# A change to a kernel

A Trainium2 kernel in raw Bass. Each change is traced through the code before it is run; then its result is given, and at the end why.

## The inputs

From the reference program:

~~~python
kernel_name = 'mk_dlrm_tower_d1_rec_r8_2b36f3'
~~~

The reference program's inputs, by name, type and shape:

~~~text
dense_ctx: float32 [2048, 16]
ids: int32 [2048, 16]
tbl_0: float32 [1250, 256]
tbl_1: float32 [12500, 256]
tbl_2: float32 [1000, 256]
tbl_3: float32 [12500, 256]
tbl_4: float32 [1250, 256]
tbl_5: float32 [1250, 256]
tbl_6: float32 [12500, 256]
tbl_7: float32 [12500, 256]
tbl_8: float32 [1000, 256]
tbl_9: float32 [12500, 256]
tbl_10: float32 [1250, 256]
tbl_11: float32 [12500, 256]
tbl_12: float32 [1250, 256]
tbl_13: float32 [12500, 256]
tbl_14: float32 [1000, 256]
tbl_15: float32 [1000, 256]
W_top1: float32 [64, 512]
b_top1: float32 [512]
W_top2: float32 [512, 256]
b_top2: float32 [256]
W_top3: float32 [256, 1]
L0_rec_Ws: float32 [3, 16, 256]
L0_rec_bs: float32 [3, 16]
~~~

## The kernel

This version passes the check below.

~~~python
from contextlib import ExitStack
import numpy as np
import concourse.bass as bass
from concourse import mybir
FP32 = mybir.dt.float32
INT32 = mybir.dt.int32
UINT32 = mybir.dt.uint32
ALU = mybir.AluOpType
ACT = mybir.ActivationFunctionType
AX = mybir.AxisListType
VOCABS = [1250, 12500, 1000, 12500, 1250, 1250, 12500, 12500, 1000, 12500, 1250, 12500, 1250, 12500, 1000, 1000]
P = 128
BATCH = 2048
F = 16
E = 256
EC = E // P
ROWS = P // F
TILES = BATCH // ROWS
PAIR = 2
STEPS = TILES // PAIR
GROUPS = BATCH // P
PER = STEPS // GROUPS
TILES_G = PAIR * PER
BLOCKS = PAIR * EC * ROWS
WRAP = F + F // 2
SHIFTS = F // 2
PAIRS = SHIFTS * F + F // 2
SUM_COLS = PAIR * PAIRS
J = 4
R = P // J
G4 = F // 4
DENSE = 16
HID1, HID2 = 512, 256
H1, H2 = HID1 // P, HID2 // P
EMB_RING = 8
EMB_T_RING = 16
PRODS_RING = 3
PT_RING = 2
LEAD = 3
FIRST_ROWS = 4 * PAIR
TURNS = 2
HALF_F = F // TURNS
PROJ, Z0_FIN, TURN_P, Z0_DIAG, Z0_SUM = 11, 9, 12, 9, 10
Z_BUILD = 16
ROUNDS = (12, 16)
FOLD = (14, 19)
REDUCE = (16, 20)
RELU_ADD = 19
Z_T, HIDDEN1, HIDDEN2, OUTPUT = 21, 23, (25, 28), 31
POOL_THREE = (0, 2, 4, 6)
def vector_blocks(k):
    return BLOCKS - (3 if k % PER in POOL_THREE and k >= PER else 2)
LAST, PREV = GROUPS - 1, GROUPS - 2
ROUND_AT = {PER * g + ROUNDS[k] + q: (k, g, q) for g in range(GROUPS) for k in range(2) for q in range(TURNS)
            if PER * g + ROUNDS[k] + q < STEPS}
END_ROUNDS = [(0, LAST, 0), (1, PREV, 0), (0, LAST, 1), (1, PREV, 1), (1, LAST, 0), (1, LAST, 1)]
ROUND_NO = {of: n for n, of in enumerate([ROUND_AT[s] for s in sorted(ROUND_AT)] + END_ROUNDS)}
SIDE_ORDER = sorted([(PER * g + at, what, g) for g in range(GROUPS) for what, at in
                     (("z0", Z0_SUM), ("z_t", Z_T), ("h2a", HIDDEN2[0]), ("h2b", HIDDEN2[1]), ("y", OUTPUT))])
SIDE_AT = {s: (what, g) for s, what, g in SIDE_ORDER}
CAT = 3 * F + DENSE
Z_AT = (DENSE, DENSE + F, DENSE + 2 * F)
PROJ_BANK, FOLD_BANK, H1_BANK = 0, (0, 1), 2
def group_at(slot, offset):
    g, rest = divmod(slot - offset, PER)
    return g if rest == 0 and 0 <= g < GROUPS else None
def at_least(eng, sem, value):
    if value > 0:
        eng.wait_ge(sem, value)
def build(nc, tables, ids_t, ident, w_cols, biases, bias_fo, bias_cat, w_proj, own_field, row_mask,
          sample_mask, fold_sel, dense_b, w_top1, b_cols1, w_top2, b_cols2, w_top3, y_out):
    ctx = ExitStack()
    with ctx:
        def sb(name, shape, dt=FP32):
            return ctx.enter_context(nc.sbuf_tensor(name, shape, dt))
        def ps(name, shape):
            return ctx.enter_context(nc.psum_tensor(name, shape, FP32))
        def sem(name):
            return ctx.enter_context(nc.semaphore(name))
        emb = sb("emb", [P, EMB_RING, PAIR * E])
        emb_t = sb("emb_t", [P, EMB_T_RING, BLOCKS * WRAP])
        prods = sb("prods", [P, PRODS_RING, BLOCKS * PAIRS])
        relu0 = sb("relu0", [P, 2, PAIR, PAIRS - F])
        own0 = sb("own0", [P, 2, TILES_G, F + 1])
        z0_rows = sb("z0_rows", [P, 2, TILES_G])
        z0_diag = sb("z0_diag", [P, P])
        z_cat = sb("z_cat", [P, GROUPS, CAT + R - F])
        z_sum = sb("z_sum", [P, 2, R])
        z_wide = sb("z_wide", [P, 2, G4, R * 4])
        proj_b = sb("proj_b", [P, PT_RING, F * 2 * F])
        relu_k = sb("relu_k", [P, 2, TURNS, J, F * R])
        ids_sb = sb("ids_sb", [P, TILES + 2], INT32)
        rows_sb = sb("rows_sb", [P, TILES], INT32)
        ident_sb = sb("ident_sb", [P, P])
        w_sb = sb("w_sb", [P, EC, 2, 2 * F])
        wp_sb = sb("wp_sb", [P, EC, 2 * F])
        bias_sb = sb("bias_sb", [P, 1])
        bias_twice = sb("bias_twice", [P, 1])
        bias_k = sb("bias_k", [P, 2])
        bias_less = sb("bias_less", [P, 1])
        bias_feat = sb("bias_feat", [P, 1])
        bias_all = sb("bias_all", [P, 1])
        own_sb = sb("own_sb", [P, F])
        row_sb = sb("row_sb", [P, ROWS])
        z_spread_dram = [nc.dram_tensor(f"z_spread{n}", (P, F * R), FP32, kind="Internal").ap() for n in range(2)]
        sample_sb = sb("sample_sb", [P, R])
        fold_sb = sb("fold_sb", [P, R])
        h0 = sb("h0", [P, 2, P])
        w1_sb = sb("w1_sb", [2 * CAT, HID1])
        w2_sb = sb("w2_sb", [P, H1, HID2])
        w3_sb = sb("w3_sb", [P, H2])
        b_cols = sb("b_cols", [P, H1 + H2])
        h1 = sb("h1", [P, 2, HID1])
        h2 = sb("h2", [P, 2, HID2])
        y_sb = sb("y_sb", [P, GROUPS])
        turn_ps = ps("turn_ps", [P, 2, PAIR * E])
        sum_ps = ps("sum_ps", [P, 2, 512])
        outer_ps = ps("outer_ps", [P, J, 512])
        SIDE = slice(SUM_COLS + F, SUM_COLS + F + P)
        ids_in = sem("ids_in")
        ident_in = sem("ident_in")
        consts_in = sem("consts_in")
        later_in = sem("later_in")
        top_in = sem("top_in")
        setup = sem("setup")
        rows_first = sem("rows_first")
        rows_ready = sem("rows_ready")
        bias_less_ready = sem("bias_less_ready")
        bias_all_ready = sem("bias_all_ready")
        gathered = [sem(f"gathered{j}") for j in range(EMB_RING)]
        gathered_first = sem("gathered_first")
        turned_first = sem("turned_first")
        emb_t_first = sem("emb_t_first")
        prods_first = sem("prods_first")
        turned = sem("turned")
        emb_t_ready = sem("emb_t_ready")
        prods_dve = sem("prods_dve")
        prods_other = [sem(f"prods_other{j}") for j in range(PRODS_RING)]
        sums_done = sem("sums_done")
        relu0_ready = sem("relu0_ready")
        bias_twice_ready = sem("bias_twice_ready")
        z0_ready = sem("z0_ready")
        diag_ready = sem("diag_ready")
        z0_done = sem("z0_done")
        z0_taken = sem("z0_taken")
        proj_done = sem("proj_done")
        proj_ready = sem("proj_ready")
        z_wide_ready = [sem(f"z_wide_ready{k}") for k in range(2)]
        outer_done = sem("outer_done")
        outer_relu = sem("outer_relu")
        fold_done = [sem(f"fold_done{k}") for k in range(2)]
        z_summed = [sem(f"z_summed{k}") for k in range(2)]
        z_ready = [sem(f"z_ready{k}") for k in range(2)]
        z_t_done = sem("z_t_done")
        h0_ready = sem("h0_ready")
        h1_done = sem("h1_done")
        h1_ready = sem("h1_ready")
        h2_done = sem("h2_done")
        h2_ready = sem("h2_ready")
        y_done = sem("y_done")
        y_ready = sem("y_ready")
        y_stored = sem("y_stored")
        zeros_ready = sem("zeros_ready")
        zeros_out = sem("zeros_out")
        z_out = sem("z_out")
        z_wide_in = sem("z_wide_in")
        end_relu_act = sem("end_relu_act")
        end_relu_dve = sem("end_relu_dve")
        h1_ready_dve = sem("h1_ready_dve")
        N_CONSTS, N_LATER, N_TOP = 4, 5, 6
        N_OTHER = 3
        def wait_side(eng, slot):
            earlier = [(kind, n) for at, kind, n in SIDE_ORDER if at <= slot and (slot - at) % 2 == 0]
            if earlier:
                kind, n = earlier[-1]
                done, count = {"z0": (z0_taken, n + 1), "z_t": (h0_ready, n + 1), "h2a": (h2_ready, H2 * n + 1),
                               "h2b": (h2_ready, H2 * n + 2), "y": (y_ready, n + 1)}[kind]
                eng.wait_ge(done, count)
        def turned_rows(k):
            if k in (2, 3):
                return outer_ps[:, k - 2, :]
            return turn_ps[:, k % 2, :]
        def first_tile():
            return outer_ps[:, 2, 0:E]
        def emb_blocks(k):
            return emb_t[:, k % EMB_T_RING, :].rearrange("p (n w) -> p n w", w=WRAP)
        def prod_blocks(k):
            return prods[:, k % PRODS_RING, :].rearrange("p (n k) -> p n k", k=PAIRS)
        def multiply(eng, k, b0, b1, own, done):
            x = emb_blocks(k)[:, b0:b1, :]
            step = [list(d) for d in x.ap]
            shifted = bass.AP(x.tensor, x.offset + 1, [step[0], step[1], [1, SHIFTS - 1], [1, F]])
            every = own.rearrange("p n (u f) -> p n u f", u=1).broadcast_to([P, b1 - b0, SHIFTS - 1, F])
            out = prod_blocks(k)[:, b0:b1, F:SHIFTS * F].rearrange("p n (s f) -> p n s f", f=F)
            eng.tensor_tensor(out, every, shifted, ALU.mult).then_inc(done, 1)
        block = ctx.enter_context(nc.Block())
        @block.sync
        def _(sp):
            sp.dma_start(ids_sb[:], ids_t).then_inc(ids_in, 16)
            sp.dma_start(ident_sb[:], ident).then_inc(ident_in, 16)
            sp.dma_start(w_sb[:], w_cols).then_inc(consts_in, 16)
            sp.dma_start(bias_sb[:], biases).then_inc(consts_in, 16)
            sp.dma_start(bias_k[:], bias_fo).then_inc(consts_in, 16)
            sp.dma_start(bias_feat[:], bias_cat).then_inc(consts_in, 16)
            sp.dma_start(wp_sb[:], w_proj).then_inc(later_in, 16)
            sp.dma_start(own_sb[:], own_field).then_inc(later_in, 16)
            sp.dma_start(row_sb[:], row_mask).then_inc(later_in, 16)
            sp.dma_start(sample_sb[:], sample_mask).then_inc(later_in, 16)
            sp.dma_start(fold_sb[:], fold_sel).then_inc(later_in, 16)
            sp.wait_ge(gathered[2], PAIR * 16)
            sp.dma_start(z_cat[:, :, 0:DENSE], dense_b).then_inc(top_in, 16)
            sp.dma_start(w1_sb[:], w_top1).then_inc(top_in, 16)
            sp.dma_start(w2_sb[:], w_top2).then_inc(top_in, 16)
            sp.dma_start(w3_sb[:], w_top3).then_inc(top_in, 16)
            sp.dma_start(b_cols[:, 0:H1], b_cols1).then_inc(top_in, 16)
            sp.dma_start(b_cols[:, H1:], b_cols2).then_inc(top_in, 16)
            sp.wait_ge(zeros_ready, 1)
            for n in range(2):
                sp.dma_start(z_spread_dram[n], z_wide[:, 0, :, :].rearrange("p q n -> p (q n)")).then_inc(zeros_out, 16)
            for g in range(LAST):
                z = z_spread_dram[g % 2]
                sp.wait_ge(zeros_out, 2 * 16)
                sp.wait_ge(z0_taken, g + 1)
                for j in range(J):
                    diagonal = bass.AP(z.tensor, z.offset + j * R * F * R, [[F * R + 4, R], [R * 4, G4], [1, 4]])
                    sp.dma_start(diagonal, z_cat[j * R:(j + 1) * R, g, Z_AT[0]:Z_AT[0] + F].rearrange("p (q a) -> p q a", q=G4)).then_inc(z_out, 16)
                sp.wait_ge(z_out, J * 16 * (g + 1))
                if g > 0:
                    sp.wait_ge(outer_done, ROUND_NO[0, g - 1, TURNS - 1] + 1)
                sp.dma_start(z_wide[:, 0, :, :].rearrange("p q n -> p (q n)"), z).then_inc(z_wide_in, 16)
            sp.wait_ge(y_ready, GROUPS - 1)
            sp.dma_start(y_out, y_sb[:]).then_inc(y_stored, 16)
            sp.wait_ge(y_stored, 16)
        @block.gpsimd
        def _(pool):
            nc.gpsimd.memset(z_wide[:, 0, :, :].rearrange("p q n -> p (q n)"), 0.0).then_inc(zeros_ready, 1)
            pool.wait_ge(rows_first, 1)
            def gather(k, t):
                if k < STEPS:
                    if t == 0:
                        at_least(pool, turned, k - EMB_RING + 1)
                    rows = rows_sb[:, PAIR * k + t:PAIR * k + t + 1].bitcast(UINT32)
                    nc.gpsimd.indirect_dma_start(
                        out=emb[:, k % EMB_RING, t * E:(t + 1) * E], out_offset=None, in_=tables,
                        in_offset=bass.IndirectOffsetOnAxis(ap=rows, axis=0)).then_inc(
                            gathered_first if (k, t) == (0, 0) else gathered[k % EMB_RING], 16)
            def half_shift(k):
                if k < STEPS:
                    if k == 0:
                        pool.wait_ge(emb_t_first, 2)
                    pool.wait_ge(emb_t_ready, 2 * (k + 1))
                    at_least(pool, sums_done, k - PRODS_RING + 1)
                    x = emb_blocks(k)
                    nc.gpsimd.tensor_tensor(prod_blocks(k)[:, :, SHIFTS * F:], x[:, :, 0:SHIFTS], x[:, :, SHIFTS:F],
                                            ALU.mult).then_inc(prods_other[k % PRODS_RING], 1)
            def last_blocks(k):
                if k < STEPS:
                    multiply(nc.gpsimd, k, vector_blocks(k), BLOCKS, emb_blocks(k)[:, vector_blocks(k):, 0:F],
                             prods_other[k % PRODS_RING])
            def z0_spread(g):
                pool.wait_ge(z0_ready, g + 1)
                at_least(pool, z0_done, g)
                z = z0_rows[:, g % 2, :].rearrange("p (q j u) -> p j q u", j=J, u=1).broadcast_to([P, J, G4, ROWS])
                m = row_sb[:].rearrange("p (a b r) -> p a b r", a=1, b=1).broadcast_to([P, J, G4, ROWS])
                nc.gpsimd.tensor_tensor(z0_diag[:].rearrange("p (j q r) -> p j q r", j=J, q=G4), z, m,
                                        ALU.mult).then_inc(diag_ready, 1)
            def z_spread(g):
                pool.wait_ge(z_ready[0], g + 1)
                if g > 0:
                    pool.wait_ge(outer_done, ROUND_NO[1, g - 1, TURNS - 1] + 1)
                z = z_cat[:, g, Z_AT[1]:Z_AT[1] + F].rearrange("p (q u a) -> p q u a", q=G4, u=1)
                m = sample_sb[:].rearrange("p (q r a) -> p q r a", q=1, a=1)
                nc.gpsimd.tensor_tensor(z_wide[:, 1, :, :].rearrange("p q (r a) -> p q r a", a=4),
                                        z.broadcast_to([P, G4, R, 4]), m.broadcast_to([P, G4, R, 4]),
                                        ALU.mult).then_inc(z_wide_ready[1], 1)
            for k in range(LEAD):
                for t in range(PAIR):
                    gather(k, t)
            pool.wait_ge(rows_ready, 1)
            pool.wait_ge(later_in, N_LATER * 16)
            for slot in range(-1, STEPS):
                gather(slot + 1 + LEAD, 0)
                half_shift(slot + 1)
                if (g := group_at(slot, Z_BUILD)) is not None:
                    z_spread(g)
                gather(slot + 1 + LEAD, 1)
                last_blocks(slot + 1)
                if (g := group_at(slot, Z0_DIAG)) is not None:
                    z0_spread(g)
            z_spread(PREV)
        @block.vector
        def _(dve):
            dve.wait_ge(ids_in, 16)
            most, offset = (ids_sb[:, TILES + n:TILES + n + 1].bitcast(FP32) for n in range(2))
            nc.vector.tensor_scalar(rows_sb[:, 0:FIRST_ROWS], ids_sb[:, 0:FIRST_ROWS], 0.0, most, ALU.max, ALU.min).then_inc(setup, 1)
            nc.vector.tensor_scalar(rows_sb[:, FIRST_ROWS:], ids_sb[:, FIRST_ROWS:TILES], 0.0, most, ALU.max, ALU.min).then_inc(setup, 1)
            dve.wait_ge(setup, 1)
            nc.vector.tensor_scalar(rows_sb[:, 0:FIRST_ROWS], rows_sb[:, 0:FIRST_ROWS], offset, None, ALU.add).then_inc(rows_first, 1)
            dve.wait_ge(setup, 2)
            nc.vector.tensor_scalar(rows_sb[:, FIRST_ROWS:], rows_sb[:, FIRST_ROWS:], offset, None, ALU.add).then_inc(rows_ready, 1)
            def products(k):
                if k < STEPS:
                    own = turned_rows(k).rearrange("p (n f) -> p n f", f=F)
                    first = 0
                    if k == 0:
                        first = BLOCKS // PAIR
                        dve.wait_ge(emb_t_first, 2)
                        multiply(nc.vector, k, 0, first, first_tile().rearrange("p (n f) -> p n f", f=F), prods_first)
                    dve.wait_ge(emb_t_ready, 2 * (k + 1))
                    at_least(dve, sums_done, k - PRODS_RING + 1)
                    multiply(nc.vector, k, first, vector_blocks(k), own[:, first:vector_blocks(k), :], prods_dve)
            def finish0(g):
                dve.wait_ge(relu0_ready, 3 * PER * (g + 1))
                at_least(dve, diag_ready, g - 1)
                nc.vector.tensor_reduce(z0_rows[:, g % 2, :], own0[:, g % 2, :, :], AX.X, ALU.add).then_inc(z0_ready, 1)
            def turn_proj(g):
                dve.wait_ge(proj_done, g + 1)
                if g >= PT_RING:
                    dve.wait_ge(outer_done, ROUND_NO[1, g - PT_RING, TURNS - 1] + 1)
                nc.vector.transpose(proj_b[:, g % PT_RING, :].rearrange("p (f m) -> p f m", f=F),
                                    outer_ps[:, PROJ_BANK, :].rearrange("p (s f) -> p f s", f=F)).then_inc(proj_ready, 1)
            def relu_add(g):
                n = ROUND_NO[1, g, 1]
                dve.wait_ge(outer_done, n + 1)
                dve.wait_ge(outer_relu, n)
                at_least(dve, fold_done[1], g)
                first, second = (relu_k[:, 1, q, :, :].rearrange("p j n -> p (j n)") for q in range(TURNS))
                nc.vector.scalar_tensor_tensor(out=second, in0=outer_ps[:].rearrange("p j n -> p (j n)"), scalar=bias_less[:],
                                               in1=first, op0=ALU.max, op1=ALU.add).then_inc(outer_relu, 1)
            def reduce_fields(k, g, src):
                dve.wait_ge(fold_done[k], g + 1)
                nc.vector.tensor_reduce(z_sum[:, k, :], src.rearrange("p (r a) -> p r a", r=R), AX.X, ALU.add).then_inc(z_summed[k], 1)
                dve.wait_ge(z_summed[k], g + 1)
                if k == 1:
                    dve.wait_ge(z_ready[0], g + 1)
                nc.vector.transpose(z_cat[:, g, Z_AT[k + 1]:Z_AT[k + 1] + R], z_sum[:, k, :]).then_inc(z_ready[k], 1)
            def z0_spread_last():
                dve.wait_ge(z0_ready, GROUPS)
                dve.wait_ge(z0_done, LAST)
                z = z0_rows[:, LAST % 2, :].rearrange("p (q j u) -> p j q u", j=J, u=1).broadcast_to([P, J, G4, ROWS])
                m = row_sb[:].rearrange("p (a b r) -> p a b r", a=1, b=1).broadcast_to([P, J, G4, ROWS])
                nc.vector.tensor_tensor(z0_diag[:].rearrange("p (j q r) -> p j q r", j=J, q=G4), z, m,
                                        ALU.mult).then_inc(diag_ready, 1)
            def z_spread_last(k, z):
                m = sample_sb[:].rearrange("p (q r a) -> p q r a", q=1, a=1)
                nc.vector.tensor_tensor(z_wide[:, k, :, :].rearrange("p q (r a) -> p q r a", a=4),
                                        z.rearrange("p (q u a) -> p q u a", q=G4, u=1).broadcast_to([P, G4, R, 4]),
                                        m.broadcast_to([P, G4, R, 4]), ALU.mult).then_inc(z_wide_ready[k], 1)
            def relu_half(k, g, q, src):
                dve.wait_ge(outer_done, ROUND_NO[k, g, q] + 1)
                dve.wait_ge(fold_done[k], g)
                nc.vector.tensor_scalar(relu_k[:, k, q, 2:, :], src, bias_k[:, k:k + 1], 0.0, ALU.add, ALU.max).then_inc(end_relu_dve, 1)
            def relu_hidden1_odd(g, bank):
                dve.wait_ge(h1_done, g + 1)
                dve.wait_ge(h2_done, H2 * (g - 1))
                for i in (1, 3):
                    nc.vector.tensor_scalar(h1[:, g % 2, i * P:(i + 1) * P], bank[:, i // 2 * P:(i // 2 + 1) * P], b_cols[:, i:i + 1], 0.0,
                                            ALU.add, ALU.max).then_inc(h1_ready_dve, 1)
            for slot in range(STEPS):
                products(slot)
                if slot == RELU_ADD - 1:
                    dve.wait_ge(bias_less_ready, 1)
                if (g := group_at(slot, RELU_ADD)) is not None:
                    relu_add(g)
                if (g := group_at(slot, Z0_FIN)) is not None:
                    finish0(g)
                if (g := group_at(slot, TURN_P)) is not None:
                    turn_proj(g)
                for k in range(2):
                    if (g := group_at(slot, REDUCE[k])) is not None:
                        reduce_fields(k, g, outer_ps[:, FOLD_BANK[k], 0:P])
            turn_proj(LAST)
            finish0(LAST)
            z0_spread_last()
            reduce_fields(0, PREV, outer_ps[:, 1, 0:P])
            dve.wait_ge(z0_done, GROUPS)
            z_spread_last(0, sum_ps[:, 1, SUM_COLS:SUM_COLS + F])
            relu_half(0, LAST, 0, outer_ps[:, 2:, :])
            relu_half(1, PREV, 0, sum_ps[:])
            relu_half(0, LAST, 1, outer_ps[:, 2:, :])
            relu_half(1, PREV, 1, sum_ps[:])
            reduce_fields(0, LAST, outer_ps[:, 0, 0:P])
            dve.wait_ge(z_ready[0], GROUPS)
            dve.wait_ge(outer_done, ROUND_NO[1, PREV, 1] + 1)
            z_spread_last(1, z_cat[:, LAST, Z_AT[1]:Z_AT[1] + F])
            reduce_fields(1, PREV, turn_ps[:, 0, 0:P])
            relu_half(1, LAST, 0, outer_ps[:, 2:, :])
            relu_half(1, LAST, 1, sum_ps[:])
            reduce_fields(1, LAST, outer_ps[:, 0, 0:P])
            relu_hidden1_odd(PREV, outer_ps[:, 3, :])
            dve.wait_ge(z_t_done, GROUPS)
            dve.wait_ge(h1_done, LAST - 1)
            nc.vector.tensor_copy(h0[:, LAST % 2, :], sum_ps[:, 0, 0:P]).then_inc(h0_ready, 1)
            relu_hidden1_odd(LAST, sum_ps[:, 1, :])
        @block.scalar
        def _(act):
            act.wait_ge(consts_in, N_CONSTS * 16)
            nc.scalar.activation(h1[:, 0, 0:1], bias_sb[:], ACT.Relu)
            nc.scalar.mul(bias_twice[:], bias_sb[:], 2.0).then_inc(bias_twice_ready, 1)
            nc.scalar.mul(bias_less[:], bias_k[:, 1:2], -1.0).then_inc(bias_less_ready, 1)
            nc.scalar.mul(bias_all[:], bias_feat[:], float(HALF_F * F)).then_inc(bias_all_ready, 1)
            act.wait_ge(bias_twice_ready, 1)
            act.wait_ge(bias_all_ready, 1)
            def take_turned(k):
                if k < STEPS:
                    act.wait_ge(turned, k + 1)
                    old = k - EMB_T_RING
                    at_least(act, sums_done, old + 1)
                    at_least(act, proj_done, old // PER + 1)
                    src = turned_rows(k).rearrange("p (n f) -> p n f", f=F)
                    out = emb_blocks(k)
                    half = BLOCKS // PAIR if k == 0 else 0
                    nc.scalar.copy(out[:, half:, 0:F], src[:, half:, :]).then_inc(emb_t_ready, 1)
                    nc.scalar.copy(out[:, half:, F:WRAP], src[:, half:, 0:F // 2]).then_inc(emb_t_ready, 1)
            def take_first_tile():
                act.wait_ge(turned_first, 1)
                src = first_tile().rearrange("p (n f) -> p n f", f=F)
                out = emb_blocks(0)[:, 0:BLOCKS // PAIR, :]
                nc.scalar.copy(out[:, :, 0:F], src).then_inc(emb_t_first, 1)
                nc.scalar.copy(out[:, :, F:WRAP], src[:, :, 0:F // 2]).then_inc(emb_t_first, 1)
            def squares(k):
                if k < STEPS:
                    if k == 0:
                        act.wait_ge(emb_t_first, 2)
                    act.wait_ge(emb_t_ready, 2 * (k + 1))
                    at_least(act, sums_done, k - PRODS_RING + 1)
                    nc.scalar.square(prod_blocks(k)[:, :, 0:F], emb_blocks(k)[:, :, 0:F]).then_inc(prods_other[k % PRODS_RING], 1)
            def relu_pairs(k):
                if k < STEPS:
                    g, i = divmod(k, PER)
                    act.wait_ge(sums_done, k + 1)
                    if i == 0:
                        at_least(act, z0_ready, g - 1)
                    for t in range(PAIR):
                        nc.scalar.activation(relu0[:, k % 2, t, :], sum_ps[:, k % 2, t * PAIRS + F:(t + 1) * PAIRS], ACT.Relu,
                                             bias=bias_twice[:, 0:1], scale=2.0,
                                             accum_out=own0[:, g % 2, PAIR * i + t, F:F + 1]).then_inc(relu0_ready, 1)
                    own = sum_ps[:, k % 2, 0:SUM_COLS].rearrange("p (t k) -> p t k", k=PAIRS)[:, :, 0:F]
                    nc.scalar.activation(own0[:, g % 2, PAIR * i:PAIR * (i + 1), 0:F], own, ACT.Relu,
                                         bias=bias_sb[:, 0:1]).then_inc(relu0_ready, 1)
            def relu_round(k, g, q):
                act.wait_ge(outer_done, ROUND_NO[k, g, q] + 1)
                at_least(act, fold_done[k], g)
                nc.scalar.activation(relu_k[:, k, q, :, :].rearrange("p j n -> p (j n)"), outer_ps[:].rearrange("p j n -> p (j n)"),
                                     ACT.Relu, bias=bias_k[:, k:k + 1]).then_inc(outer_relu, 1)
            def relu_hidden2(g, i, src):
                act.wait_ge(h2_done, H2 * g + i + 1)
                at_least(act, y_done, g - 1)
                nc.scalar.activation(h2[:, g % 2, i * P:(i + 1) * P], src, ACT.Relu,
                                     bias=b_cols[:, H1 + i:H1 + i + 1]).then_inc(h2_ready, 1)
            def take_side(slot, what, g):
                if what == "z0":
                    act.wait_ge(z0_done, g + 1)
                    nc.scalar.copy(z_cat[:, g, Z_AT[0]:Z_AT[0] + F], sum_ps[:, slot % 2, SUM_COLS:SUM_COLS + F]).then_inc(z0_taken, 1)
                elif what == "z_t":
                    act.wait_ge(z_t_done, g + 1)
                    at_least(act, h1_done, g - 1)
                    nc.scalar.activation(h0[:, g % 2, :], sum_ps[:, slot % 2, SIDE], ACT.Identity, bias=bias_all[:, 0:1]).then_inc(h0_ready, 1)
                elif what in ("h2a", "h2b"):
                    relu_hidden2(g, 0 if what == "h2a" else 1, sum_ps[:, slot % 2, SIDE])
                else:
                    act.wait_ge(y_done, g + 1)
                    nc.scalar.copy(y_sb[:, g:g + 1], sum_ps[:, slot % 2, SUM_COLS + F:SUM_COLS + F + 1]).then_inc(y_ready, 1)
            def relu_hidden1(g):
                act.wait_ge(h1_done, g + 1)
                at_least(act, h2_done, H2 * (g - 1))
                for i in range(H1):
                    src = outer_ps[:, H1_BANK + i % 2, i // 2 * P:(i // 2 + 1) * P]
                    nc.scalar.activation(h1[:, g % 2, i * P:(i + 1) * P], src, ACT.Relu,
                                         bias=b_cols[:, i:i + 1]).then_inc(h1_ready, 1)
            def relu_hidden1_even(g, bank):
                act.wait_ge(h1_done, g + 1)
                act.wait_ge(h2_done, H2 * (g - 1))
                for i in (0, 2):
                    nc.scalar.activation(h1[:, g % 2, i * P:(i + 1) * P], bank[:, i // 2 * P:(i // 2 + 1) * P], ACT.Relu,
                                         bias=b_cols[:, i:i + 1]).then_inc(h1_ready, 1)
            def relu_half(k, g, q, src):
                act.wait_ge(outer_done, ROUND_NO[k, g, q] + 1)
                act.wait_ge(fold_done[k], g)
                nc.scalar.activation(relu_k[:, k, q, 0:2, :], src, ACT.Relu, bias=bias_k[:, k:k + 1]).then_inc(end_relu_act, 1)
            take_first_tile()
            for k in range(3):
                take_turned(k)
                squares(k)
            for slot in range(STEPS):
                if slot == HIDDEN1 - 2:
                    act.wait_ge(top_in, N_TOP * 16)
                if slot - 1 in ROUND_AT and (ROUND_AT[slot - 1][0], ROUND_AT[slot - 1][2]) != (1, 1):
                    relu_round(*ROUND_AT[slot - 1])
                if (g := group_at(slot - 1, HIDDEN1)) is not None:
                    relu_hidden1(g)
                ahead = 3 if slot == 0 else slot + 2
                if slot != 1:
                    take_turned(ahead)
                if slot == STEPS - 1:
                    relu_hidden1(LAST - 2)
                relu_pairs(slot)
                if slot in SIDE_AT:
                    take_side(slot, *SIDE_AT[slot])
                if slot != 1:
                    squares(ahead)
            relu_hidden2(LAST - 2, 0, sum_ps[:, 0, SIDE])
            act.wait_ge(z_wide_ready[0], 1)
            nc.scalar.copy(z_cat[:, LAST, Z_AT[0]:Z_AT[0] + F], sum_ps[:, 1, SUM_COLS:SUM_COLS + F]).then_inc(z0_taken, 1)
            relu_hidden2(LAST - 2, 1, turn_ps[:, 0, 0:P])
            relu_half(0, LAST, 0, outer_ps[:, 0:2, :])
            relu_half(1, PREV, 0, turn_ps[:])
            relu_half(0, LAST, 1, outer_ps[:, 0:2, :])
            relu_half(1, PREV, 1, turn_ps[:])
            relu_half(1, LAST, 0, outer_ps[:, 0:2, :])
            relu_half(1, LAST, 1, turn_ps[:])
            act.wait_ge(y_done, LAST - 1)
            nc.scalar.copy(y_sb[:, LAST - 2:LAST - 1], outer_ps[:, 2, 0:1]).then_inc(y_ready, 1)
            act.wait_ge(z_t_done, LAST)
            nc.scalar.copy(h0[:, PREV % 2, :], outer_ps[:, 1, 0:P]).then_inc(h0_ready, 1)
            relu_hidden1_even(PREV, outer_ps[:, 2, :])
            relu_hidden1_even(LAST, turn_ps[:, 1, :])
            relu_hidden2(PREV, 0, turn_ps[:, 0, 0:P])
            relu_hidden2(PREV, 1, outer_ps[:, 1, 0:P])
            relu_hidden2(LAST, 0, outer_ps[:, 0, 0:P])
            relu_hidden2(LAST, 1, outer_ps[:, 2, 0:P])
            act.wait_ge(y_done, GROUPS)
            nc.scalar.copy(y_sb[:, PREV:], sum_ps[:, 0, 0:2]).then_inc(y_ready, 1)
        @block.tensor
        def _(pe):
            pe.wait_ge(ident_in, 16)
            def wait_gathered(k):
                if k < STEPS:
                    pe.wait_ge(gathered[k % EMB_RING], PAIR * 16 * (k // EMB_RING + 1) - (16 if k % EMB_RING == 0 else 0))
            def wait_sums_read(slot):
                at_least(pe, relu0_ready, 3 * min(slot - 1, STEPS - (slot - STEPS) % 2))
            def turn(k):
                if k < STEPS:
                    if k < 4:
                        if k == 0:
                            pe.wait_ge(gathered_first, 16)
                        else:
                            wait_gathered(k)
                    else:
                        pe.wait_ge(prods_dve, k - 1)
                    for i in range(PAIR * EC):
                        if (k, i) == (0, EC):
                            last.then_inc(turned_first, 1)
                            wait_gathered(0)
                        if i == 2 and k - 4 in SIDE_AT:
                            wait_side(pe, k - 4)
                        if i == 3:
                            wait_sums_read(k - 2)
                        out = first_tile() if k == 0 and i < EC else turned_rows(k)
                        last = nc.tensor.transpose(out[:, i * P:(i + 1) * P], emb[:, k % EMB_RING, i * P:(i + 1) * P],
                                                   ident_sb[:])
                    last.then_inc(turned, 1)
            def sum_pairs(k):
                if k < STEPS:
                    if k >= STEPS - 2:
                        pe.wait_ge(prods_dve, k + 1)
                        wait_side(pe, k - 2)
                        wait_sums_read(k)
                    pe.wait_ge(prods_other[k % PRODS_RING], N_OTHER * (k // PRODS_RING + 1))
                    x = prods[:, k % PRODS_RING, :].rearrange("p (t c r k) -> p c r t k", t=PAIR, c=EC, r=ROWS)
                    for c in range(EC):
                        for odd in range(2):
                            for s in range(ROWS // 2):
                                if (c, odd, s) == (1, 1, 1) and (g := group_at(k, ROUNDS[0])) is not None:
                                    pe.wait_ge(z_wide_in, 16 * (g + 1))
                                if (c, odd, s) == (1, 1, 2) and k > 0:
                                    wait_gathered(k + 3)
                                if (c, odd, s) == (1, 1, 3) and (g := group_at(k, PROJ)) is not None and g > 0:
                                    pe.wait_ge(outer_relu, ROUND_NO[1, g - 1, TURNS - 1] + 1)
                                last = nc.tensor.matmul(sum_ps[s * 2 * F:(s + 1) * 2 * F, k % 2, 0:SUM_COLS], w_sb[:, c, odd, :],
                                                        x[:, c, 2 * s + odd, :, :], start=c == 0 and odd == 0,
                                                        stop=c == EC - 1 and odd == 1)
                    last.then_inc(sums_done, 1)
            def turn_features(g, out):
                pe.wait_ge(z_ready[1], g + 1)
                for half in range(2):
                    last = nc.tensor.matmul(out[half * CAT:(half + 1) * CAT, :], z_cat[:, g, 0:CAT], ident_sb[:], start=True, stop=True)
                last.then_inc(z_t_done, 1)
            def hidden2(g, i, out):
                for a in range(H1):
                    last = nc.tensor.matmul(out, w2_sb[:, a, i * P:(i + 1) * P], h1[:, g % 2, a * P:(a + 1) * P],
                                            start=a == 0, stop=a == H1 - 1)
                last.then_inc(h2_done, 1)
            def output(g, out):
                pe.wait_ge(h2_ready, H2 * (g + 1))
                for i in range(H2):
                    last = nc.tensor.matmul(out, h2[:, g % 2, i * P:(i + 1) * P], w3_sb[:, i:i + 1], start=i == 0, stop=i == H2 - 1)
                last.then_inc(y_done, 1)
            def side(slot, what, g):
                if slot >= STEPS - 2:
                    wait_sums_read(slot)
                    wait_side(pe, slot - 2)
                if what == "z0":
                    pe.wait_ge(diag_ready, g + 1)
                    nc.tensor.matmul(sum_ps[:, slot % 2, SUM_COLS:SUM_COLS + F], z0_diag[:], own_sb[:],
                                     start=True, stop=True).then_inc(z0_done, 1)
                elif what == "z_t":
                    turn_features(g, sum_ps[:, slot % 2, SIDE])
                elif what in ("h2a", "h2b"):
                    pe.wait_ge(h1_ready, H1 * (g + 1))
                    hidden2(g, 0 if what == "h2a" else 1, sum_ps[:, slot % 2, SIDE])
                else:
                    output(g, sum_ps[:, slot % 2, SUM_COLS + F:SUM_COLS + F + 1])
            def outer_round(k, g, q):
                if q > 0:
                    pe.wait_ge(outer_relu, ROUND_NO[k, g, q])
                for j in ((2, 3, 0, 1), (0, 1, 2, 3))[k]:
                    if q == 0 and j == 2 and k == 0:
                        pe.wait_ge(proj_ready, g + 1)
                    if q == 0 and j == 0 and k == 1:
                        pe.wait_ge(z_wide_ready[1], g + 1)
                    if q == 0 and j == 2 and k == 1:
                        at_least(pe, h1_ready, H1 * g)
                    if q == 0 and j == 1 and k == 0:
                        at_least(pe, z_ready[1], g)
                    last = outer_product(k, g, q, j, outer_ps[:, j, :])
                last.then_inc(outer_done, 1)
            def end_round(k, g, q, banks):
                for j in range(J):
                    last = outer_product(k, g, q, j, banks[j])
                last.then_inc(outer_done, 1)
            def outer_product(k, g, q, j, out):
                y = proj_b[j * R:(j + 1) * R, g % PT_RING, :].rearrange("p (n k) -> p k n", k=2)
                return nc.tensor.matmul(out, y[:, k, q * HALF_F * F:(q + 1) * HALF_F * F],
                                        z_wide[j * R:(j + 1) * R, k, :, :].rearrange("p q n -> p (q n)"), start=True, stop=True)
            def project(g):
                pe.wait_ge(emb_t_ready, 2 * PER * (g + 1))
                x = emb_t[:, g % 2 * PER:(g % 2 + 1) * PER, :].rearrange("p (q a) (t c r w) -> p a t c q r w",
                                                                         a=2, t=PAIR, c=EC, r=ROWS)
                for c in range(EC):
                    for j in range(J):
                        last = nc.tensor.matmul(outer_ps[j * R:(j + 1) * R, PROJ_BANK, :], wp_sb[:, c, :],
                                                x[:, j // 2, j % 2, c, :, :, 0:F], start=c == 0, stop=c == EC - 1)
                last.then_inc(proj_done, 1)
            def fold(k, g):
                pe.wait_ge(outer_relu, ROUND_NO[k, g, TURNS - 1] + 1)
                for q in range(k, TURNS):
                    last = add_round(k, q, outer_ps[:, FOLD_BANK[k], 0:P], q == k, q == TURNS - 1)
                last.then_inc(fold_done[k], 1)
            def end_fold(k, g, q, out):
                last = add_round(k, q, out, q == 0, q == TURNS - 1)
                if q == TURNS - 1:
                    last.then_inc(fold_done[k], 1)
            def add_round(k, q, out, first, final):
                for n in range(G4):
                    for j in range(J):
                        last = nc.tensor.matmul(out[j * R:(j + 1) * R, :], fold_sb[:], relu_k[:, k, q, j, n * P:(n + 1) * P],
                                                start=first and n == 0, stop=final and n == G4 - 1)
                return last
            def wait_end_relus(k, g, q):
                n = END_ROUNDS.index((k, g, q)) + 1
                pe.wait_ge(end_relu_act, n)
                pe.wait_ge(end_relu_dve, n)
            def hidden1(g, banks):
                pe.wait_ge(h0_ready, g + 1)
                for i in range(H1):
                    rows = slice(i % 2 * CAT, (i % 2 + 1) * CAT)
                    last = nc.tensor.matmul(banks[i % 2][:, i // 2 * P:(i // 2 + 1) * P], w1_sb[rows, i * P:(i + 1) * P],
                                            h0[rows, g % 2, :], start=True, stop=True)
                last.then_inc(h1_done, 1)
            turn(0)
            turn(1)
            turn(2)
            pe.wait_ge(consts_in, N_CONSTS * 16)
            h1_banks = (outer_ps[:, H1_BANK, :], outer_ps[:, H1_BANK + 1, :])
            for slot in range(STEPS):
                if slot == PROJ:
                    pe.wait_ge(later_in, N_LATER * 16)
                if slot == HIDDEN1 - 2:
                    pe.wait_ge(top_in, N_TOP * 16)
                if slot == 0:
                    turn(3)
                    pe.wait_ge(prods_first, 1)
                if slot < 2:
                    pe.wait_ge(prods_dve, slot + 1)
                else:
                    turn(slot + 2)
                if slot in SIDE_AT:
                    side(slot, *SIDE_AT[slot])
                if slot == STEPS - 1:
                    pe.wait_ge(outer_relu, ROUND_NO[0, PREV, 1] + 1)
                    hidden1(LAST - 2, h1_banks)
                    project(LAST)
                sum_pairs(slot)
                if (g := group_at(slot, PROJ)) is not None:
                    project(g)
                for k in range(2):
                    if (g := group_at(slot, FOLD[k])) is not None and (k, g) != (0, PREV):
                        fold(k, g)
                if slot in ROUND_AT:
                    outer_round(*ROUND_AT[slot])
                if (g := group_at(slot, HIDDEN1)) is not None and slot < STEPS - 1:
                    hidden1(g, h1_banks)
            outer = [outer_ps[:, j, :] for j in range(J)]
            other = [turn_ps[:, 0, :], turn_ps[:, 1, :], sum_ps[:, 0, :], sum_ps[:, 1, :]]
            end_fold(0, PREV, 0, outer_ps[:, 1, 0:P])
            end_fold(0, PREV, 1, outer_ps[:, 1, 0:P])
            pe.wait_ge(h1_ready, H1 * (LAST - 1))
            pe.wait_ge(relu0_ready, 3 * (STEPS - 1))
            hidden2(LAST - 2, 0, sum_ps[:, 0, SIDE])
            pe.wait_ge(relu0_ready, 3 * STEPS)
            pe.wait_ge(y_ready, LAST - 2)
            pe.wait_ge(diag_ready, GROUPS)
            nc.tensor.matmul(sum_ps[:, 1, SUM_COLS:SUM_COLS + F], z0_diag[:], own_sb[:], start=True, stop=True).then_inc(z0_done, 1)
            hidden2(LAST - 2, 1, turn_ps[:, 0, 0:P])
            pe.wait_ge(proj_ready, GROUPS)
            pe.wait_ge(z_ready[0], LAST)
            pe.wait_ge(z_wide_ready[0], 1)
            end_round(0, LAST, 0, outer)
            pe.wait_ge(z_wide_ready[1], LAST)
            pe.wait_ge(h2_ready, H2 * (LAST - 1))
            pe.wait_ge(z0_taken, GROUPS)
            end_round(1, PREV, 0, other)
            wait_end_relus(0, LAST, 0)
            end_round(0, LAST, 1, outer)
            wait_end_relus(1, PREV, 0)
            end_round(1, PREV, 1, other)
            wait_end_relus(0, LAST, 1)
            end_fold(0, LAST, 0, outer_ps[:, 0, 0:P])
            end_fold(0, LAST, 1, outer_ps[:, 0, 0:P])
            wait_end_relus(1, PREV, 1)
            end_fold(1, PREV, 0, turn_ps[:, 0, 0:P])
            end_fold(1, PREV, 1, turn_ps[:, 0, 0:P])
            pe.wait_ge(z_wide_ready[1], GROUPS)
            end_round(1, LAST, 0, outer)
            pe.wait_ge(z_ready[1], LAST)
            end_round(1, LAST, 1, other)
            wait_end_relus(1, LAST, 0)
            output(LAST - 2, outer_ps[:, 2, 0:1])
            turn_features(PREV, outer_ps[:, 1, 0:P])
            end_fold(1, LAST, 0, outer_ps[:, 0, 0:P])
            wait_end_relus(1, LAST, 1)
            end_fold(1, LAST, 1, outer_ps[:, 0, 0:P])
            pe.wait_ge(y_ready, LAST - 1)
            hidden1(PREV, (outer_ps[:, 2, :], outer_ps[:, 3, :]))
            turn_features(LAST, sum_ps[:, 0, 0:P])
            pe.wait_ge(h1_ready, H1 * (LAST - 1) + 2)
            pe.wait_ge(h1_ready_dve, 2)
            hidden2(PREV, 0, turn_ps[:, 0, 0:P])
            hidden1(LAST, (turn_ps[:, 1, :], sum_ps[:, 1, :]))
            hidden2(PREV, 1, outer_ps[:, 1, 0:P])
            pe.wait_ge(h1_ready, H1 * (LAST - 1) + 4)
            pe.wait_ge(h1_ready_dve, 4)
            hidden2(LAST, 0, outer_ps[:, 0, 0:P])
            hidden2(LAST, 1, outer_ps[:, 2, 0:P])
            output(PREV, sum_ps[:, 0, 0:1])
            output(LAST, sum_ps[:, 0, 1:2])
def shape_constants():
    row_of = np.arange(P) // F
    field_of = np.arange(P) % F
    in_32 = np.arange(P) % R
    return dict(
        id_limits=np.tile(np.stack([np.array(VOCABS) - 1, np.cumsum([0] + VOCABS[:-1])], axis=1).astype(np.float32), (ROWS, 1)),
        ident=np.eye(P, dtype=np.float32),
        own_field=(field_of[:, None] == np.arange(F)[None, :]).astype(np.float32),
        row_mask=(row_of[:, None] == np.arange(ROWS)[None, :]).astype(np.float32),
        sample_mask=(in_32[:, None] == np.arange(R)[None, :]).astype(np.float32),
        fold_sel=(field_of[:, None] == np.arange(R)[None, :] % F).astype(np.float32))
def kernel(**inputs):
    import concourse.bacc as bacc
    from concourse.bass_utils import run_bass_kernel_spmd
    x = {name: np.asarray(a) for name, a in inputs.items()}
    ids = x["ids"].reshape(GROUPS, J, G4, ROWS, F).transpose(3, 4, 0, 2, 1).reshape(P, TILES)
    w = x["L0_rec_Ws"].reshape(3, F, EC, P).transpose(3, 0, 2, 1)
    w_cols = np.zeros((P, EC, 2, 2 * F), w.dtype)
    w_cols[:, :, 0, :F] = w[:, 0]
    w_cols[:, :, 1, F:] = w[:, 0]
    b = x["L0_rec_bs"]
    b_cat = np.zeros((P, 1), b.dtype)
    b_cat[Z_AT[2]:CAT, 0] = b_cat[CAT + Z_AT[2]:, 0] = b[2]
    w_top1 = np.concatenate([x["W_top1"][3 * F:], x["W_top1"][:3 * F]], axis=0)
    const = shape_constants()
    arrays = {
        "tables": np.concatenate([x[f"tbl_{i}"] for i in range(F)], axis=0),
        "ids_t": np.concatenate([ids, const["id_limits"].view(np.int32)], axis=1), "ident": const["ident"],
        "w_cols": w_cols, "biases": np.tile(b[0].reshape(F, 1), (ROWS, 1)),
        "bias_fo": np.tile(b[1:3].T, (P // F, 1)), "bias_cat": b_cat,
        "w_proj": w[:, 1:3].transpose(0, 2, 3, 1).reshape(P, EC, 2 * F),
        "own_field": const["own_field"], "row_mask": const["row_mask"], "sample_mask": const["sample_mask"],
        "fold_sel": const["fold_sel"], "dense_b": x["dense_ctx"].reshape(GROUPS, P, DENSE).transpose(1, 0, 2),
        "w_top1": np.concatenate([w_top1, w_top1], axis=0), "b_cols1": x["b_top1"].reshape(H1, P).T,
        "w_top2": x["W_top2"].reshape(H1, P, HID2).transpose(1, 0, 2), "b_cols2": x["b_top2"].reshape(H2, P).T,
        "w_top3": x["W_top3"].reshape(H2, P).T,
    }
    arrays = {name: np.ascontiguousarray(a) for name, a in arrays.items()}
    nc = bacc.Bacc("TRN2", target_bir_lowering=False, num_devices=1)
    args = [nc.dram_tensor(name, a.shape, mybir.dt.from_np(a.dtype), kind="ExternalInput").ap() for name, a in arrays.items()]
    y = nc.dram_tensor("y", (P, GROUPS), FP32, kind="ExternalOutput").ap()
    build(nc, *args, y)
    r = run_bass_kernel_spmd(nc, [arrays], core_ids=[0])
    return np.ascontiguousarray(r.results[0]["y"].T).reshape(BATCH, 1)
~~~

## The check

Each version is built for the chip and then run in the instruction-level simulator with its race detector on. The run must end, and the outputs must be finite and agree with the reference within bounds. A version can fail by a data race, a semaphore race, a deadlock, NaN or inf, wrong values, a read of memory that it has not written, or a refusal by the build. The simulator fills memory that was never written with NaN and refuses most reads of bytes that still belong to an earlier tile.

## Change 1, to the kernel above

~~~diff
--- before.py
+++ after.py
@@ -47,7 +47,7 @@
 REDUCE = (16, 20)
 RELU_ADD = 19
 Z_T, HIDDEN1, HIDDEN2, OUTPUT = 21, 23, (25, 28), 31
-POOL_THREE = (0, 2, 4, 6)
+POOL_THREE = (0, 1, 2, 4, 5, 6)
 def vector_blocks(k):
     return BLOCKS - (3 if k % PER in POOL_THREE and k >= PER else 2)
 LAST, PREV = GROUPS - 1, GROUPS - 2
@@ -55,6 +55,7 @@
             if PER * g + ROUNDS[k] + q < STEPS}
 END_ROUNDS = [(0, LAST, 0), (1, PREV, 0), (0, LAST, 1), (1, PREV, 1), (1, LAST, 0), (1, LAST, 1)]
 ROUND_NO = {of: n for n, of in enumerate([ROUND_AT[s] for s in sorted(ROUND_AT)] + END_ROUNDS)}
+RELUS = 2
 SIDE_ORDER = sorted([(PER * g + at, what, g) for g in range(GROUPS) for what, at in
                      (("z0", Z0_SUM), ("z_t", Z_T), ("h2a", HIDDEN2[0]), ("h2b", HIDDEN2[1]), ("y", OUTPUT))])
 SIDE_AT = {s: (what, g) for s, what, g in SIDE_ORDER}
@@ -322,11 +323,11 @@
             def relu_add(g):
                 n = ROUND_NO[1, g, 1]
                 dve.wait_ge(outer_done, n + 1)
-                dve.wait_ge(outer_relu, n)
+                dve.wait_ge(outer_relu, RELUS * n)
                 at_least(dve, fold_done[1], g)
                 first, second = (relu_k[:, 1, q, :, :].rearrange("p j n -> p (j n)") for q in range(TURNS))
                 nc.vector.scalar_tensor_tensor(out=second, in0=outer_ps[:].rearrange("p j n -> p (j n)"), scalar=bias_less[:],
-                                               in1=first, op0=ALU.max, op1=ALU.add).then_inc(outer_relu, 1)
+                                               in1=first, op0=ALU.max, op1=ALU.add).then_inc(outer_relu, RELUS)
             def reduce_fields(k, g, src):
                 dve.wait_ge(fold_done[k], g + 1)
                 nc.vector.tensor_reduce(z_sum[:, k, :], src.rearrange("p (r a) -> p r a", r=R), AX.X, ALU.add).then_inc(z_summed[k], 1)
@@ -438,10 +439,11 @@
                     own = sum_ps[:, k % 2, 0:SUM_COLS].rearrange("p (t k) -> p t k", k=PAIRS)[:, :, 0:F]
                     nc.scalar.activation(own0[:, g % 2, PAIR * i:PAIR * (i + 1), 0:F], own, ACT.Relu,
                                          bias=bias_sb[:, 0:1]).then_inc(relu0_ready, 1)
-            def relu_round(k, g, q):
+            def relu_round(k, g, q, half):
                 act.wait_ge(outer_done, ROUND_NO[k, g, q] + 1)
                 at_least(act, fold_done[k], g)
-                nc.scalar.activation(relu_k[:, k, q, :, :].rearrange("p j n -> p (j n)"), outer_ps[:].rearrange("p j n -> p (j n)"),
+                j = slice(half * 2, half * 2 + 2)
+                nc.scalar.activation(relu_k[:, k, q, j, :].rearrange("p j n -> p (j n)"), outer_ps[:, j, :].rearrange("p j n -> p (j n)"),
                                      ACT.Relu, bias=bias_k[:, k:k + 1]).then_inc(outer_relu, 1)
             def relu_hidden2(g, i, src):
                 act.wait_ge(h2_done, H2 * g + i + 1)
@@ -486,19 +488,21 @@
                 if slot == HIDDEN1 - 2:
                     act.wait_ge(top_in, N_TOP * 16)
                 if slot - 1 in ROUND_AT and (ROUND_AT[slot - 1][0], ROUND_AT[slot - 1][2]) != (1, 1):
-                    relu_round(*ROUND_AT[slot - 1])
+                    relu_round(*ROUND_AT[slot - 1], 0)
                 if (g := group_at(slot - 1, HIDDEN1)) is not None:
                     relu_hidden1(g)
                 ahead = 3 if slot == 0 else slot + 2
                 if slot != 1:
                     take_turned(ahead)
+                if slot - 1 in ROUND_AT and (ROUND_AT[slot - 1][0], ROUND_AT[slot - 1][2]) != (1, 1):
+                    relu_round(*ROUND_AT[slot - 1], 1)
+                if slot == 1 or slot > 2:
+                    squares(3 if slot == 1 else slot + 1)
                 if slot == STEPS - 1:
                     relu_hidden1(LAST - 2)
                 relu_pairs(slot)
                 if slot in SIDE_AT:
                     take_side(slot, *SIDE_AT[slot])
-                if slot != 1:
-                    squares(ahead)
             relu_hidden2(LAST - 2, 0, sum_ps[:, 0, SIDE])
             act.wait_ge(z_wide_ready[0], 1)
             nc.scalar.copy(z_cat[:, LAST, Z_AT[0]:Z_AT[0] + F], sum_ps[:, 1, SUM_COLS:SUM_COLS + F]).then_inc(z0_taken, 1)
@@ -566,7 +570,7 @@
                                 if (c, odd, s) == (1, 1, 2) and k > 0:
                                     wait_gathered(k + 3)
                                 if (c, odd, s) == (1, 1, 3) and (g := group_at(k, PROJ)) is not None and g > 0:
-                                    pe.wait_ge(outer_relu, ROUND_NO[1, g - 1, TURNS - 1] + 1)
+                                    pe.wait_ge(outer_relu, RELUS * (ROUND_NO[1, g - 1, TURNS - 1] + 1))
                                 last = nc.tensor.matmul(sum_ps[s * 2 * F:(s + 1) * 2 * F, k % 2, 0:SUM_COLS], w_sb[:, c, odd, :],
                                                         x[:, c, 2 * s + odd, :, :], start=c == 0 and odd == 0,
                                                         stop=c == EC - 1 and odd == 1)
@@ -602,9 +606,9 @@
                 else:
                     output(g, sum_ps[:, slot % 2, SUM_COLS + F:SUM_COLS + F + 1])
             def outer_round(k, g, q):
-                if q > 0:
-                    pe.wait_ge(outer_relu, ROUND_NO[k, g, q])
-                for j in ((2, 3, 0, 1), (0, 1, 2, 3))[k]:
+                for j in ((2, 3, 0, 1), (0, 1, 2, 3))[k] if q == 0 else range(J):
+                    if q > 0 and j % 2 == 0:
+                        pe.wait_ge(outer_relu, RELUS * ROUND_NO[k, g, q] - 1 + j // 2)
                     if q == 0 and j == 2 and k == 0:
                         pe.wait_ge(proj_ready, g + 1)
                     if q == 0 and j == 0 and k == 1:
@@ -633,8 +637,8 @@
                                                 x[:, j // 2, j % 2, c, :, :, 0:F], start=c == 0, stop=c == EC - 1)
                 last.then_inc(proj_done, 1)
             def fold(k, g):
-                pe.wait_ge(outer_relu, ROUND_NO[k, g, TURNS - 1] + 1)
                 for q in range(k, TURNS):
+                    pe.wait_ge(outer_relu, RELUS * ROUND_NO[k, g, TURNS - 1] + q + 1)
                     last = add_round(k, q, outer_ps[:, FOLD_BANK[k], 0:P], q == k, q == TURNS - 1)
                 last.then_inc(fold_done[k], 1)
             def end_fold(k, g, q, out):
@@ -678,7 +682,7 @@
                 if slot in SIDE_AT:
                     side(slot, *SIDE_AT[slot])
                 if slot == STEPS - 1:
-                    pe.wait_ge(outer_relu, ROUND_NO[0, PREV, 1] + 1)
+                    pe.wait_ge(outer_relu, RELUS * (ROUND_NO[0, PREV, 1] + 1))
                     hidden1(LAST - 2, h1_banks)
                     project(LAST)
                 sum_pairs(slot)
~~~

### Trace

1. The hunks, in order.
 - `POOL_THREE` gains 1 and 5: the split of `prods` blocks between Vector and GpSimd.
 - `RELUS = 2`: a new scale for `outer_relu`.
 - `relu_add`: waits for `RELUS * n` and increments by `RELUS`.
 - `relu_round` gains `half`: two activations over `outer_ps` banks 0-1 and 2-3 into matching `relu_k` slices, +1 each.
 - Scalar loop: half 0, `take_turned`, half 1, then `squares` at a new place and for another index.
 - `sum_pairs`: scaled wait before `project`.
 - `outer_round`: for q=1, order 0..3 with waits at j=0 and j=2.
 - `fold`: the wait moves inside the q loop.
 - Slot 127: scaled wait.

2. Numbers: `TILES` = 256, `STEPS` = 128, `GROUPS` = 16, `PER` = 8, `BLOCKS` = 32. Rounds (0,g,q) sit at slots 8g+12+q up to g=14, and (1,g,q) at 8g+16+q up to g=13. Sorted they give (0,0,0)=0, (0,0,1)=1, (1,0,0)=2, (1,0,1)=3, (0,1,0)=4.

3. `vector_blocks(k)` is 29 or 30 for k of 8 and over. Vector multiplies blocks up to it, GpSimd from it, through the same function, so the split has no hole or overlap. GpSimd's operands are `emb_blocks` and `prods`, both SBUF. `last_blocks` follows `half_shift` of the same k, whose waits cover `emb_t_ready` and `sums_done`. This closes.

4. Counts of `outer_relu`. Each Scalar round adds 1+1 and each `relu_add` adds 2, so after round n the value is 2n+2. Rounds 0, 1, 2 give 2, 4, 6; `relu_add(0)` waits for 2·3=6 and makes 8. The users are `relu_add`, `sum_pairs`, `outer_round`, `fold` and slot 127, and every one is scaled.
 Can Scalar's increments for round 4 mix with the +2 for round 3? Round 4's activations wait for `outer_done` 5. PE issues round 4 in slot 20, after `fold(1, 0)` in slot 19 waited for 2·3+1+1=8. PE therefore stands between them and no wait can be met by the wrong increment.

5. Is +2 on a Vector instruction legal? The Trainium skill's overview lists compute semaphores as incrementing by 1. The raw semaphore call takes a count, and nothing printed refuses 2. Some doubt about the build remains; no printed line shows a refusal.

6. `outer_round` for q=1, n=1 at slot 13: j=0 waits for 2·1-1=1, j=2 for 2. Value 1 means that half 0 of round 0 is complete, so banks 0-1 have been read; value 2 frees banks 2-3. For n=3 (slot 17) the waits are 5 and 6, and round 2 produces exactly those.
 Does PE write bank 0 while Scalar reads banks 2-3? Yes, but the Trainium skill's PSUM page places collisions in the same bank and quadrant; these banks differ. The changed order (0,1,2,3 for k=0) meets no other user, since no fold, `project` or `hidden1` falls between slots 12 and 13.

7. `fold(0, 0)` at slot 14, n=1. q=0 waits for 3 and q=1 for 4. The q=0 pass reads `relu_k[:, 0, 0]` in all four j, complete at 2. It writes bank 0, whose reader is half 0 of round 1, complete at 3. Half 1 of round 1 may still be reading banks 2-3 and writing `relu_k[:, 0, 1, 2:4]`; the q=1 pass reads those after 4.
 For k=1 only q=1 runs, with n=3: the wait is 6+1+1=8, the `relu_add` value. Its PSUM reads of all banks are over by then.

8. Overwrites of `relu_k`: both halves wait for `fold_done[k]` at g, and the last fold of that k follows all reads of it. `relu_add` waits for 2n, so both halves of (1,g,0) are written when it reads `first`. No gap here.

9. After round (0,g,1), `fold(0, g)` waited for the full count, so round (1,g,0) in slot 8g+16 finds all banks read by Scalar; bank 0 also waits through `z_wide_ready[1]`, which follows `z_ready[0]` and hence `reduce_fields`. The group 14 fold is left out of the loop; slot 127 waits for 2·(`ROUND_NO[0, PREV, 1]`+1), which covers both halves from Scalar slot 126 before `project(LAST)` writes bank 0 and `end_fold` reads `relu_k`.

10. `squares` coverage. Before the loop: 0, 1, 2. Slot 0: none. Slot 1: 3. Slot 2: none. Slot 3: 4. Slot 4: 5. Slot 126: 127. Slot 127 calls 128, which returns. Each k is squared once.
 `squares(3)` waits for `sums_done` 1, which `relu_pairs(0)` already met. `squares(s+1)` waits for `emb_t_ready` 2(s+2), done a slot earlier, and `sums_done` s-1, from PE slot s-2. Because `take_turned(s+2)` precedes it, `emb_t_ready` may be higher, but all increments come in order from Scalar, so the threshold still implies completion.

11. Can the later `squares` mix counts on `prods_other[k % 3]`? For k+3 every producer waits for `sums_done` k+1, which follows PE's wait for k's three increments. The count at the wait for k can only come from k and earlier.

12. Deadlock: Scalar slot s now holds half 1 behind `take_turned(s+2)`. That needs PE's `turn(s+2)`, the head of PE slot s. The turn needs `relu0_ready` 3(s-1) (through `relu_pairs(s-2)`), side copies from Scalar slot s-2, and `prods_dve` s+1. `products(s)` needs `sums_done` s-2 and `emb_t` from Scalar slot s-2. Vector's work of slot s-1 ahead of it, say `reduce_fields(0, g)` at 8g+16, needs the PE fold of 8g+14 and Scalar's half 1 of slot 8g+14; both are earlier. PE's own wait for half 1 stands in `outer_round` or `fold`, after the turn in its slot. PE slot s-1 needs `squares(s-1)`, from Scalar slot s-2. PE slot 4's `sum_pairs(4)` needs `squares(4)`, in Scalar slot 3 ahead of `relu_pairs(3)`. No cycle.

13. `take_turned(s+2)` at s=8g+14 waits for `proj_done` g+1, from PE slot 8g+11. That slot's scaled wait is met by `relu_add` in Vector slot 8g+11, whose 2n needs Scalar slot 8g+9. The chain runs backwards in slots only. `relu_hidden1` falls in slots 0 mod 8, where slot-1 is never a round, so it does not split a pair of halves.

14. Forecast: no fault found. The riskiest new access is PE writing banks 0-1 of the second round while Scalar still reads banks 2-3; `pe.wait_ge(outer_relu, RELUS * ROUND_NO[k, g, q] - 1 + j // 2)` closes it. The remaining doubt is the +2 increment.

Verdict before the run: it passes the check (chance of passing: 88 in 100).

### Result

The version passed the check. It also gave the right result on a Trainium2 chip.

## Why change 1 passed

A near version failed with a data race:

~~~text
PsumBankConflict: PSUM bank conflict (core 0): PE WRITE(outer_ps) and the earlier Activation READ(outer_ps) both use PSUM bank 4, partitions 0-31, and nothing orders them: the earlier instruction is Activation instruction #99 and engine PE is only synchronized with Activation instructions through #92.
Prior Instruction I-2590 : ACT Activation wait:S[outer_done]>=2 out=[dt.float32@relu_k_set+2048:[[8192, 128], [1, 2048]]] in=[dt.float32@outer_ps_set:[[2048, 128], [1, 2048]], dt.float32@bias_k_set:[[2, 128], [1, 1]], 1, 0] func=ActivationFunctionType.Relu  update:S[outer_relu]++1
[cut]
~~~

From that version to this one (the hunks that bear on the fault; 6 others are left out):

~~~diff
--- before.py
+++ after.py
@@ -56,5 +56,5 @@
 END_ROUNDS = [(0, LAST, 0), (1, PREV, 0), (0, LAST, 1), (1, PREV, 1), (1, LAST, 0), (1, LAST, 1)]
 ROUND_NO = {of: n for n, of in enumerate([ROUND_AT[s] for s in sorted(ROUND_AT)] + END_ROUNDS)}
-RELUS = 1
+RELUS = 2
 SIDE_ORDER = sorted([(PER * g + at, what, g) for g in range(GROUPS) for what, at in
                      (("z0", Z0_SUM), ("z_t", Z_T), ("h2a", HIDDEN2[0]), ("h2b", HIDDEN2[1]), ("y", OUTPUT))])
@@ -440,8 +440,9 @@
                     nc.scalar.activation(own0[:, g % 2, PAIR * i:PAIR * (i + 1), 0:F], own, ACT.Relu,
                                          bias=bias_sb[:, 0:1]).then_inc(relu0_ready, 1)
-            def relu_round(k, g, q):
+            def relu_round(k, g, q, half):
                 act.wait_ge(outer_done, ROUND_NO[k, g, q] + 1)
                 at_least(act, fold_done[k], g)
-                nc.scalar.activation(relu_k[:, k, q, :, :].rearrange("p j n -> p (j n)"), outer_ps[:].rearrange("p j n -> p (j n)"),
+                j = slice(half * 2, half * 2 + 2)
+                nc.scalar.activation(relu_k[:, k, q, j, :].rearrange("p j n -> p (j n)"), outer_ps[:, j, :].rearrange("p j n -> p (j n)"),
                                      ACT.Relu, bias=bias_k[:, k:k + 1]).then_inc(outer_relu, 1)
             def relu_hidden2(g, i, src):
@@ -636,5 +639,5 @@
             def fold(k, g):
                 for q in range(k, TURNS):
-                    pe.wait_ge(outer_relu, RELUS * (ROUND_NO[k, g, q] + 1))
+                    pe.wait_ge(outer_relu, RELUS * ROUND_NO[k, g, TURNS - 1] + q + 1)
                     last = add_round(k, q, outer_ps[:, FOLD_BANK[k], 0:P], q == k, q == TURNS - 1)
                 last.then_inc(fold_done[k], 1)
~~~

The change most easily breaks at `fold`, where PE writes `outer_ps[:, FOLD_BANK[k], 0:P]` while the next round's relu may still be reading that bank. The deciding rule is on the Trainium skill's PSUM page and in the message: two engines may not use one PSUM bank and quadrant unordered.

In the near version `RELUS = 1` and `fold` waited for `RELUS * (ROUND_NO[k, g, q] + 1)`. For `fold(0, 0)`, q=0, that is 1: only round 0's relu is finished. Round 1's single activation, which waits for `outer_done` at 2, reads all of `outer_ps`. The message names this read ("wait:S[outer_done]>=2") and a PE write to bank 4, the first of `outer_ps` after two banks each for `turn_ps` and `sum_ps`. The PE instruction itself is cut; it is likely the first matmul of `fold(0, 0)`.

Here the wait is `RELUS * ROUND_NO[k, g, TURNS - 1] + q + 1`, or 2·1+0+1 = 3. `relu_round` gives one increment per half, so 3 means that round 1's half 0 has read banks 0 and 1, and PE may write bank 0. Half 1 may still be reading banks 2 and 3, which the q=0 pass does not write. The q=1 pass waits for 4 before it reads the second round's `relu_k`.

The kernel before the change waited once for the whole last round.

The trace in hindsight. Step 7 decided it: "It writes bank 0, whose reader is half 0 of round 1, complete at 3" is the order that the near version lacked. Step 14 instead ranked the `outer_round` write as riskiest, while the near version's fault is at the fold.

Step 13 is false in "`relu_hidden1` falls in slots 0 mod 8": `relu_hidden1(LAST - 2)` runs in slot 127, which is 7 mod 8. Slot 126 is no round, so its conclusion stands.

Step 12 is false in "PE's own wait for half 1 stands in outer_round or fold": the wait of slot 127 before `hidden1(LAST - 2, h1_banks)`, named in step 9, is another.

Step 9 goes too far in "finds all banks read by Scalar": from g=1 on, `hidden1(g - 1)` writes banks 2 and 3 in PE slot 8g+15, after that fold, and Scalar reads them in its slot 8g+16. The unchanged wait on `h1_ready` at j=2 of `outer_round` orders those reads, so no fault follows.

The result settles the doubt of step 5: the build took the increment of 2.

To carry over. When a wait is moved into a loop so that a fold starts earlier, check not only that its inputs are ready but that every reader of the PSUM bank it overwrites has finished, counting the semaphore value for the first pass.
